# A change to a kernel

A Trainium2 kernel in Tile for eight cores. Each change is traced through the code before it is run; then its result is given, and at the end why.

## The inputs

From the reference program:

~~~python
kernel_name = 'mk_conv_preact_d2_conv_nchw256_r2_dc9fe8'
~~~

The reference program's inputs, by name, type and shape, before any split over the cores:

~~~text
x: bfloat16 [2, 128, 128, 128]
L0_conv_Wa: bfloat16 [128, 128]
L0_conv_ba: bfloat16 [128]
L0_conv_Wb: bfloat16 [128, 128]
L0_conv_bb: bfloat16 [128]
L0_conv_Wg: bfloat16 [128, 128]
L0_conv_bg: bfloat16 [128]
L0_conv_Wo: bfloat16 [128, 128]
L0_conv_bo: bfloat16 [128]
L1_conv_w_off: bfloat16 [18, 128, 3, 3]
L1_conv_b_off: bfloat16 [18]
L1_conv_w_def: bfloat16 [128, 128, 3, 3]
~~~

## The kernel

This version passes the check below.

~~~python
from concourse import bass, mybir
from concourse.kernels.custom_comms.operand import get_peer_info
from concourse.libnrt import ArmIdentity
from concourse.masks import make_identity
BF = mybir.dt.bfloat16
F32 = mybir.dt.float32
ACT = mybir.ActivationFunctionType
ALU = mybir.AluOpType
H = 128
W = 128
C = 128
CL = 16
RQ = 32
RS = RQ + 6
ZW = 138
NBX = 22
NB = 23
BYS = [(0, 3), (3, 8)]
GB = [(e - a) * NB - 1 for a, e in BYS]
GP = [(e - a) * NB + (e - a) * NB % 2 for a, e in BYS]
ZPB = NB + 1 + 128
NCLS = 24
WIN = 120
MTN = [12, 8]
MTS = 153
RAD = 2
EPS = 1e-5
THRESH = 2.0
I32 = mybir.dt.int32
F16 = mybir.dt.float16
NARM = 128
XS = 84
PIECES = [(i, i + 1) for i in range(8)]
PA = {ArmIdentity(k, n=NARM).logical: ArmIdentity(k, n=NARM).pa for k in range(NARM)}
def input_shard_spec():
    return {"x": (None, ("core_a", "core_b", "hbm"), None, None)}
def kernel(tc, ins, outs):
    nc = tc.nc
    x = ins["x"]
    out = outs[0]
    with (
        tc.sbuf_pool(name="const", bufs=1) as const,
        tc.sbuf_pool(name="keep", bufs=1) as keep,
        tc.psum_pool(name="psum", bufs=1) as psum,
    ):
        def ps_f(name):
            return psum.tile([128, 512], F32, name=name, tag="f", bufs=5)
        def ps_t(name):
            return psum.tile([128, 1024], BF, name=name, tag="t", bufs=3)
        stage0 = tc.sbuf_pool(name="stage0", bufs=1)
        s0 = stage0.__enter__()
        xin = s0.tile([128, 2, CL, W], BF, name="xin")
        for g in range(4):
            for b in range(2):
                nc.sync.dma_start(
                    out=xin[:, b, 4 * g:4 * g + 4, :],
                    in_=x[b, 4 * g:4 * g + 4, :, :].rearrange("c h w -> h c w"),
                )
        wts = const.tile([128, 4, 128], BF, name="wts")
        bias = const.tile([128, 3], BF, name="bias")
        bbc = const.tile([128, 128], BF, name="bbc")
        boff = const.tile([1, 18], BF, name="boff")
        w18 = s0.tile([18, C, 9], BF, name="w18")
        wdn = s0.tile([128, C, 9], BF, name="wdn")
        for i, n in enumerate(["Wa", "Wg", "Wb"]):
            nc.scalar.dma_start(out=wts[:, i, :], in_=ins["L0_conv_" + n][:, :])
        for i, n in enumerate(["ba", "bg", "bo"]):
            nc.scalar.dma_start(out=bias[:, i:i + 1], in_=ins["L0_conv_" + n][:].unsqueeze(1))
        nc.scalar.dma_start(out=bbc[:], in_=ins["L0_conv_bb"][:].partition_broadcast(128))
        nc.scalar.dma_start(out=wts[:, 3, :], in_=ins["L0_conv_Wo"][:, :])
        nc.sync.dma_start(out=w18[:], in_=ins["L1_conv_w_off"][:, :, :, :].rearrange("j c a b -> j c (a b)"))
        nc.sync.dma_start(out=boff[:], in_=ins["L1_conv_b_off"][:].unsqueeze(0))
        nc.sync.dma_start(out=wdn[:], in_=ins["L1_conv_w_def"][:, :, :, :].rearrange("o c a b -> o c (a b)"))
        ident = const.tile([128, 128], BF, name="ident")
        make_identity(nc, ident[:])
        ones = const.tile([128, 128], F32, name="ones")
        nc.vector.memset(ones[:], 1.0 / 128.0)
        warm = const.tile([128, 1], BF, name="warm")
        nc.vector.memset(warm[:], 0.0)
        nc.scalar.activation(warm[:], warm[:], ACT.Sigmoid)
        mts = [keep.tile([128, NCLS * MTS + 8], BF, name="mt%d" % i) for i in range(3)]
        nc.vector.memset(mts[0][:], 0.0)
        e0 = const.tile([128, 128], BF, name="e0")
        nc.vector.memset(e0[:], 0.0)
        nc.vector.memset(e0[0:1, :], 1.0)
        z = keep.tile([128, 40, ZW], BF, name="z")
        zp = [keep.tile([128, 24, ZPB], BF, name="zp%d" % i) for i in range(2)]
        x1c = keep.tile([128, RQ, W], BF, name="x1c")
        osb = x1c
        x1t = keep.tile([128, 3 + 2 * H + 3, CL], BF, name="x1t")
        far = const.tile([128, 2], F32, name="far")
        nc.gpsimd.memset(far[:], 0.0)
        fars = const.tile([128, 8, 2], F32, name="fars")
        dcol = const.tile([128, 5], F32, name="dcol")
        mhalf = const.tile([128, 8], F32, name="mhalf")
        nc.gpsimd.memset(mhalf[:], -0.5)
        for d in range(5):
            nc.gpsimd.memset(dcol[:, d:d + 1], float(RAD - d))
        nc.gpsimd.memset(x1t[:, 0:3, :], 0.0)
        nc.gpsimd.memset(x1t[:, 259:262, :], 0.0)
        zd = tc.dram_tile([RS, ZW, C], BF, name="zd")
        zero = s0.tile([RS, 7 * C], BF, name="zero")
        recv = s0.tile([128, 8, RS * CL], BF, name="recv")
        ssend = const.tile([128, 8, 6, 4], F32, name="ssend")
        srecv = const.tile([128, 8, 24], F32, name="srecv")
        emask = const.tile([128, 32], F32, name="emask")
        expand = const.tile([128, 32, 4], F32, name="expand")
        brow = const.tile([128, NCLS, 18], BF, name="brow")
        stat1 = const.tile([128, 8, 2], F32, name="stat1")
        stat2 = const.tile([128, 8, 2], F32, name="stat2")
        sc1 = const.tile([128, 2, 8], F32, name="sc1")
        sc2 = const.tile([128, 2, 8], F32, name="sc2")
        with tc.sbuf_pool(name="l0", bufs=2) as l0:
            gms = {}
            def comb_a(mv, u0, n, eng=nc.gpsimd):
                me, va = mv[:, u0:u0 + n, 0], mv[:, u0:u0 + n, 1]
                sq = l0.tile([128, 8], F32, name="sq")
                eng.tensor_tensor(sq[:, 0:n], me, me, op=ALU.mult)
                eng.tensor_tensor(va, sq[:, 0:n], va, op=ALU.add)
                ps = ps_t("pst")[:].bitcast(F32)
                nc.tensor.matmul(ps[:, 0:2 * n], lhsT=ones[:], rhs=mv[:, u0:u0 + n, :].rearrange("p n s -> p (n s)"), start=True, stop=True)
                gms[u0] = ps
            def comb_b(u0, n, sc, negmean, eng=nc.gpsimd):
                gm = l0.tile([128, 16], F32, name="gm")
                if eng is nc.vector:
                    nc.vector.tensor_copy(gm[:, 0:2 * n], gms[u0][:, 0:2 * n])
                else:
                    nc.scalar.activation(gm[:, 0:2 * n], gms[u0][:, 0:2 * n], ACT.Copy)
                gv = gm[:, 0:2 * n].rearrange("p (n s) -> p n s", s=2)
                sq = l0.tile([128, 8], F32, name="sq")
                nm = l0.tile([128, 8], F32, name="nm")
                eng.tensor_tensor(sq[:, 0:n], gv[:, :, 0], gv[:, :, 0], op=ALU.mult)
                eng.tensor_tensor(sq[:, 0:n], gv[:, :, 1], sq[:, 0:n], op=ALU.subtract)
                if negmean:
                    eng.tensor_scalar(sc[:, 1, u0:u0 + n], gv[:, :, 0], -1.0, None, op0=ALU.mult)
                    return eng.tensor_scalar(sc[:, 0, u0:u0 + n], sq[:, 0:n], 0.0, EPS, op0=ALU.max, op1=ALU.add)
                eng.tensor_scalar(sq[:, 0:n], sq[:, 0:n], 0.0, EPS, op0=ALU.max, op1=ALU.add)
                eng.tensor_scalar(nm[:, 0:n], gv[:, :, 0], -1.0, None, op0=ALU.mult)
                nc.gpsimd.tensor_tensor(sc[:, 0, u0:u0 + n], sq[:, 0:n], mhalf[:, 0:n], op=ALU.pow)
                return nc.gpsimd.tensor_tensor(sc[:, 1, u0:u0 + n], nm[:, 0:n], sc[:, 0, u0:u0 + n], op=ALU.mult)
            def xu(u):
                return xin[:, u % 2, 4 * (u // 2):4 * (u // 2) + 4, :]
            def stats1(u):
                bs = l0.tile([128, 6], F32, name="bs")
                nc.vector.bn_stats(bs[:], xu(u).rearrange("p c w -> p (c w)"))
                nc.vector.bn_aggr(stat1[:, u, :], bs[:])
            live = {}
            def stage_a(u):
                ptr = ps_t("ptr")
                for j in range(4):
                    nc.tensor.transpose(ptr[:, j * 128:(j + 1) * 128], xu(u)[:, j, :], ident[:])
                pT = l0.tile([128, 512], BF, name="pT")
                nc.vector.tensor_scalar(pT[:], ptr[:, 0:512], sc1[:, 0, u:u + 1], sc1[:, 1, u:u + 1], op0=ALU.mult, op1=ALU.add)
                live[u] = [pT]
            def stage_b(u):
                pT, = live[u]
                pa = ps_f("pa")
                nc.tensor.matmul(pa[:], lhsT=wts[:, 0, :], rhs=pT[:], start=True, stop=True)
                pb = ps_f("pb")
                for j in range(4):
                    nc.tensor.matmul(pb[:, j * 128:(j + 1) * 128], lhsT=pT[:, j * 128:(j + 1) * 128], rhs=wts[:, 2, :], start=True, stop=True)
                pg = ps_f("pg")
                nc.tensor.matmul(pg[:], lhsT=wts[:, 1, :], rhs=pT[:], start=True, stop=True)
                aT = l0.tile([128, 512], BF, name="aT")
                nc.scalar.activation(aT[:], pa[:], ACT.Identity, bias=bias[:, 0:1])
                bm = l0.tile([128, 4, 128], BF, name="bm")
                pbv = pb[:].rearrange("p (c l) -> p c l", c=4)
                if u % 2:
                    nc.scalar.activation(bm[:], pbv, ACT.Copy)
                else:
                    nc.vector.tensor_tensor(bm[:], pbv, bbc[:].unsqueeze(1).to_broadcast([128, 4, 128]), op=ALU.add)
                gT = l0.tile([128, 512], BF, name="gT")
                nc.scalar.activation(gT[:], pg[:], ACT.Sigmoid, bias=bias[:, 1:2])
                live[u] = [aT, bm, gT]
            def stage_c(u):
                aT, bm, gT = live[u]
                pab = ps_f("pab")
                if u % 2:
                    nc.tensor.matmul(pab[:], lhsT=bbc[:], rhs=aT[:], start=True, stop=False)
                for j in range(4):
                    nc.tensor.matmul(pab[:, j * 128:(j + 1) * 128], lhsT=bm[:, j, :], rhs=aT[:, j * 128:(j + 1) * 128], start=(u % 2 == 0), stop=(j == 3 or u % 2 == 0))
                m = l0.tile([128, 512], BF, name="m")
                nc.vector.tensor_tensor(m[:], pab[:], gT[:], op=ALU.mult)
                live[u] = [m]
            def stage_d(u):
                m, = live.pop(u)
                b, g = u % 2, u // 2
                po = ps_f("po")
                nc.tensor.matmul(po[:], lhsT=wts[:, 3, :], rhs=m[:], start=True, stop=False)
                for j in range(4):
                    live["po"] = nc.tensor.matmul(po[:, j * 128:(j + 1) * 128], lhsT=xu(u)[:, j, :], rhs=ident[:], start=False, stop=(j == 3)).ins
                nc.scalar.activation(
                    x1t[:, 3 + 128 * b:131 + 128 * b, 4 * g:4 * g + 4].rearrange("p h c -> p c h"),
                    po[:].rearrange("p (c h) -> p c h", c=4), ACT.Identity, bias=bias[:, 2:3])
                bs2 = l0.tile([128, 6], F32, name="bs2")
                nc.vector.bn_stats(bs2[:], po[:])
                nc.vector.bn_aggr(stat2[:, u, :], bs2[:])
                eng = nc.vector if u >= 4 else nc.gpsimd
                eng.tensor_tensor(stat2[:, u, 0:1], stat2[:, u, 0:1], bias[:, 2:3], op=ALU.add)
            def warm_pe(n):
                pw = ps_f("warm")
                for i in range(n):
                    nc.tensor.matmul(pw[:], lhsT=ident[:], rhs=mts[0][:, 0:512], start=True, stop=True)
            def fill(u0, u1, eng=nc.gpsimd):
                g0, g1 = u0 // 2, u1 // 2
                for b in range(2):
                    live["fill"] = eng.tensor_copy(
                        ssend[:, 4 * b:4 * b + 4, 0:2, g0:g1],
                        sc2[:].rearrange("p s (g b) -> p b s g", b=2)[:, b, :, g0:g1].unsqueeze(1).to_broadcast([128, 4, 2, g1 - g0])).ins
            with tc.manual_schedule():
                stats1(0)
                comb_a(stat1, 0, 1, nc.vector)
                stats1(1)
                comb_a(stat1, 1, 1, nc.vector)
                comb_b(0, 1, sc1, False, nc.vector)
                stats1(2)
                comb_b(1, 1, sc1, False, nc.vector)
            for t in range(11):
                if t >= 2 and t - 2 < 8:
                    stage_c(t - 2)
                if t < 8:
                    stage_a(t)
                if t == 0:
                    stats1(3)
                    comb_a(stat1, 2, 2)
                    comb_b(2, 2, sc1, False)
                    stats1(4)
                    stats1(5)
                if 1 <= t < 9:
                    stage_b(t - 1)
                if t == 1:
                    stats1(6)
                    stats1(7)
                    comb_a(stat1, 4, 4)
                    with tc.issue_after(comb_b(4, 4, sc1, False).ins):
                        nc.gpsimd.memset(brow[:], 0.0)
                        nc.gpsimd.memset(z[:, :, 0:3], 0.0)
                        nc.gpsimd.memset(z[:, :, 131:ZW], 0.0)
                        nc.gpsimd.memset(z[:, RS:40, 3:131], 0.0)
                        for G in range(2):
                            nc.gpsimd.memset(zp[G][:, :, (BYS[G][1] - BYS[G][0] + 1) * NB:ZPB], 0.0)
                            nc.gpsimd.memset(zp[G][:, 0:12, 0:NB], 0.0)
                        for S in range(8):
                            b, q = S // 4, S % 4
                            nc.gpsimd.memset(ssend[:, S, 2, :], -1.0e30 if q == 0 else 0.0)
                            nc.gpsimd.memset(ssend[:, S, 3, :], -1.0e30 if q == 3 else 0.0)
                            nc.gpsimd.memset(ssend[:, S, 4, :], float(b))
                            nc.gpsimd.memset(ssend[:, S, 5, :], float(RQ * q))
                        nc.gpsimd.tensor_copy(emask[:], ident[:, 0:32])
                        nc.gpsimd.tensor_copy(expand[:], ident[:, 0:32].unsqueeze(2).to_broadcast([128, 32, 4]))
                        nc.gpsimd.memset(zero[:], 0.0)
                        nc.gpsimd.dma_start(out=zd[:, 0:3, :].rearrange("r w c -> r (w c)"), in_=zero[:, 0:3 * C])
                        nc.gpsimd.dma_start(out=zd[:, 131:ZW, :].rearrange("r w c -> r (w c)"), in_=zero[:])
                if t >= 3:
                    stage_d(t - 3)
                if t == 7:
                    comb_a(stat2, 0, 4)
                    comb_b(0, 4, sc2, True)
                    fill(0, 4)
                    with tc.issue_after(live["fill"]):
                        nc.gpsimd.memset(mts[1][:], 0.0)
                if t == 10:
                    with tc.issue_after(live["po"]):
                        warm_pe(6)
                    comb_a(stat2, 4, 4, nc.vector)
                    comb_b(4, 4, sc2, True, nc.vector)
            with tc.collective(replica_groups=[list(range(8))], shared_outs=[recv[:], srecv[:]], sems=2) as cc:
                xs = x1t[:, 0:38, :]
                src = bass.AP(tensor=xs.tensor, offset=xs.offset, ap=[list(xs.ap[0]), [32 * CL, 8], [1, RS * CL]])
                inc0 = cc.remote_dma_broadcast_einops(recv[:], src, remote_sem=cc.sems[0], rearrange="R p S f -> S p R f")
                fill(4, 8, nc.vector)
                inc1 = cc.remote_dma_broadcast_einops(
                    srecv[:], ssend[:].rearrange("p r h c -> p r (h c)"), remote_sem=cc.sems[1], rearrange="R p S f -> S p R f")
                woff0 = l0.tile([128, 9, 18], BF, name="woff0", bufs=1)
                pt = ps_t("pw")
                for k in range(9):
                    nc.tensor.transpose(pt[:, k * 18:(k + 1) * 18], w18[:, :, 8 - k], ident[0:18, 0:18])
                nc.scalar.activation(woff0[:].rearrange("c k j -> c (k j)"), pt[:, 0:162], ACT.Copy)
                wd0 = l0.tile([128, 9, 128], BF, name="wd0", bufs=1)
                for h in range(2):
                    pt = ps_t("pw")
                    n = 5 if h == 0 else 4
                    for k in range(n):
                        nc.tensor.transpose(pt[:, k * 128:(k + 1) * 128], wdn[:, :, h * 5 + k], ident[:])
                    nc.scalar.activation(wd0[:, h * 5:h * 5 + n, :].rearrange("c k o -> c (k o)"), pt[:, 0:n * 128], ACT.Copy)
                cc.wait_inc(cc.sems[0], inc0, acquire=[recv[:]])
                cc.wait_inc(cc.sems[1], inc1, acquire=[srecv[:]])
            seq = tc.manual_schedule()
            seq.__enter__()
            nc.gpsimd.tensor_copy(brow[0:1, :, :], boff[:].unsqueeze(1).to_broadcast([1, NCLS, 18]))
            rowt = s0.tile([128, RS, C], BF, name="rowt")
            ztok = s0.tile([128, RS, C], BF, name="ztok")
            rv = recv[:].rearrange("p s (h c) -> p h s c", c=CL)
            sv = srecv[:].rearrange("p s (r g) -> p r s g", g=4)
            nm3 = s0.tile([128, 3, 8, 4, 4], BF, name="nm3")
            groups = [(0, 8), (8, 16), (16, 24), (24, 32), (32, RS)]
            pzs = {}
            def center(gi):
                r0, r1 = groups[gi]
                for a, e, row in ((r0, min(r1, 3), 1), (max(r0, 3), min(r1, 35), 0), (max(r0, 35), r1, 2)):
                    if a < e:
                        nc.vector.tensor_tensor(
                            rowt[:, a:e, :].rearrange("p h (s c) -> p h s c", s=8), rv[:, a:e, :, :],
                            nm3[:, row, :, :, :].rearrange("p s g j -> p s (g j)").unsqueeze(1).to_broadcast([128, e - a, 8, CL]), op=ALU.add)
            def ztrans(gi):
                r0, r1 = groups[gi]
                pz = ps_t("pzt")[:] if gi < 2 else ps_f("pz")[:].bitcast(BF)
                for r in range(r0, r1):
                    nc.tensor.transpose(pz[:, (r - r0) * 128:(r - r0 + 1) * 128], rowt[:, r, :], ident[:])
                pzs[gi] = (pz[:, 0:(r1 - r0) * 128].rearrange("p (r w) -> p r w", w=128))
            def zrows(a, e, eng):
                gi = a // 8
                dst, src = z[:, a:e, 3:131], pzs[gi][:, a - 8 * gi:e - 8 * gi, :]
                if eng == "a":
                    nc.scalar.activation(dst, src, ACT.Relu)
                else:
                    nc.vector.tensor_scalar(dst, src, 0.0, None, op0=ALU.max)
            def resid(gi):
                r0, r1 = groups[gi]
                a, e = max(r0, 3), min(r1, 35)
                nc.vector.tensor_scalar(x1c[:, a - 3:e - 3, :], pzs[gi][:, a - r0:e - r0, :], cst[:, 1:2], None, op0=ALU.subtract)
            def tokens(r0, r1):
                nc.vector.tensor_scalar(ztok[:, r0:r1, :], rowt[:, r0:r1, :], 0.0, None, op0=ALU.max)
                nc.sync.dma_start(out=zd[r0:r1, 3:131, :].rearrange("r w c -> w r c"), in_=ztok[:, r0:r1, :])
            zt = z[:, 0:1, 0:1]
            def zview(row, ap):
                return bass.AP(tensor=zt.tensor, offset=zt.offset + row, ap=[list(zt.ap[0])] + ap)
            def phase_copy(G, yph, eng):
                b0, b1 = BYS[G][0] + (yph < 2), BYS[G][1] + 1
                n = b1 - b0
                j0 = (b0 - BYS[G][0]) * NB
                dst = zp[G][:, yph * 6:yph * 6 + 6, j0:j0 + n * NB].rearrange("p x (y j) -> p x y j", j=NB)
                src = zview((4 * b0 + yph) * ZW, [[1, 6], [4 * ZW, n], [6, NB]])
                if eng == "a":
                    nc.scalar.activation(dst, src, ACT.Copy)
                elif eng == "v":
                    nc.vector.tensor_copy(dst, src)
                else:
                    nc.gpsimd.tensor_copy(dst, src)
            woff = const.tile([128, 9, 18], BF, name="woff")
            wd = const.tile([128, 9, 128], BF, name="wd")
            hats = [keep.tile([128, 5, NCLS, 9, 2], BF, name="hat%d" % i) for i in range(2)]
            ttr = [keep.tile([128, 432], F32, name="ttr%d" % i) for i in range(2)]
            pos = [None, None]
            def offsets(G):
                po = ps_f("poff")
                pos[G] = po
                nc.tensor.matmul(po[:, 0:432], lhsT=e0[:], rhs=brow[:].rearrange("p c j -> p (c j)"), start=True, stop=False)
                pv = po[:, 0:432].rearrange("p (y x j) -> p y x j", y=4, x=6)
                for ry in range(-1, 5):
                    for rx in range(-1, 7):
                        y0, y1 = max(ry - 1, 0), min(ry + 1, 3) + 1
                        x0, x1 = max(rx - 1, 0), min(rx + 1, 5) + 1
                        wv = woff[:].rearrange("c (a b) j -> c a b j", a=3)[:, y0 - ry + 1:y1 - ry + 1, x0 - rx + 1:x1 - rx + 1, :]
                        sy, sx = 3 + ry, 3 + rx
                        st = (sy // 4) * NB + sx // 6
                        lhs = zp[G][:, (sy % 4) * 6 + sx % 6, st:st + 128]
                        nc.tensor.matmul(pv[:, y0:y1, x0:x1, :], lhsT=lhs, rhs=wv, start=False, stop=(ry == 4 and rx == 6))
            tts = {}
            def make_hat(G, d):
                if d == 0:
                    tts[G] = s0.tile([128, 5, 432], F16, name="tt") if G == 0 else l1.tile([128, 5, 432], F16, name="tt", tag="S")
                tt = ttr[G][:] if d == RAD else tts[G][:, d, :]
                nc.scalar.activation(tt, pos[G][:, 0:432], ACT.Abs, bias=dcol[:, d:d + 1])
                hv = hats[G][:].rearrange("p d c k a -> p d (c k a)")
                nc.vector.tensor_scalar(hv[:, d, :], tt, 1.0, -1.0, op0=ALU.min, op1=ALU.add)
            def far_max(G):
                nc.vector.tensor_reduce(far[0:GB[G], G:G + 1], ttr[G][0:GB[G], :], axis=mybir.AxisListType.X, op=ALU.max)
            def products(G, k, eng):
                hat = hats[G]
                mt = mts[k % 3]
                gb = GB[G]
                hv = hat[0:gb, :, :, k, :].rearrange("p d c a -> p c d a")
                hy = hv[:, :, :, 0:1].to_broadcast([gb, NCLS, 5, 5])
                hx = hv[:, :, :, 1].unsqueeze(2).to_broadcast([gb, NCLS, 5, 5])
                d0 = mt[0:gb, 26:27]
                o = bass.AP(tensor=d0.tensor, offset=d0.offset, ap=[list(d0.ap[0]), [MTS, NCLS], [12, 5], [1, 5]])
                eng.tensor_tensor(o, hy, hx, op=ALU.mult)
            nmv = sv[:, 1, :, :].unsqueeze(3).to_broadcast([128, 8, 4, 4])
            nc.vector.tensor_copy(nm3[:, 0, :, :, :], nmv)
            for r in (1, 2):
                nc.gpsimd.tensor_tensor(nm3[:, r, :, :, :], nmv, sv[:, 1 + r, :, :].unsqueeze(3).to_broadcast([128, 8, 4, 4]), op=ALU.add)
            center(1)
            center(0)
            sm = const.tile([128, 2, 8, 4], F32, name="sm")
            nc.vector.tensor_tensor(
                sm[:], sv[:, 0:2, :, :], emask[:].rearrange("p (s g) -> p s g", g=4).unsqueeze(1).to_broadcast([128, 2, 8, 4]), op=ALU.mult)
            sr = const.tile([128, 2], F32, name="sr")
            nc.vector.tensor_reduce(sr[:], sm[:].rearrange("p r s g -> p r (s g)"), axis=mybir.AxisListType.X, op=ALU.add)
            for gi in range(2, 5):
                center(gi)
            warm_pe(5)
            ztrans(1)
            ztrans(0)
            pst = ps_t("pst2")[:].bitcast(F32)
            nc.tensor.matmul(pst[:, 0:2], lhsT=expand[:].rearrange("p s j -> p (s j)"), rhs=sr[:], start=True, stop=True)
            cst = const.tile([128, 2], F32, name="cst")
            ztrans(2)
            ztrans(3)
            ztrans(4)
            zrows(8, 16, "a")
            zrows(0, 8, "a")
            nc.vector.tensor_copy(cst[:], pst[:, 0:2])
            nc.gpsimd.tensor_tensor(cst[:, 0:1], cst[:, 0:1], mhalf[:, 0:1], op=ALU.pow)
            nc.gpsimd.memset(mts[2][:], 0.0)
            for yph, eng in ((2, "v"), (3, "a"), (0, "v"), (1, "v")):
                phase_copy(0, yph, eng)
            nc.vector.tensor_scalar(woff[:], woff0[:], cst[:, 0:1], None, op0=ALU.mult)
            zrows(16, 24, "a")
            tokens(0, 14)
            zrows(24, 32, "a")
            tokens(14, 26)
            zrows(32, RS, "a")
            phase_copy(1, 0, "a")
            tokens(26, RS)
            offsets(0)
            resid(0)
            for yph, eng in ((2, "v"), (3, "g"), (1, "g")):
                phase_copy(1, yph, eng)
            resid(1)
            for d in range(5):
                make_hat(0, d)
                if d == 1:
                    resid(2)
            for k in range(3):
                products(0, k, nc.gpsimd if k % 2 else nc.vector)
                if k == 0:
                    resid(3)
                    resid(4)
            offsets(1)
            nc.vector.tensor_scalar(wd[:], wd0[:], cst[:, 0:1], None, op0=ALU.mult)
        stage0.__exit__(None, None, None)
        with tc.sbuf_pool(name="l1", bufs=2, reuse_waits="tile") as l1:
            msb = [l1.tile([WIN, 216, GP[i]], BF, name="msb%d" % i, bufs=1) for i in range(2)]
            def mt_group(G, k, h, eng):
                ky, kx = k // 3, k % 3
                off = (2 - ky) * 12 + 2 - kx
                mt = mts[k % 3]
                gb, gp = GB[G], GP[G]
                n = MTN[G]
                ptr = ps_f("pmf")[:].bitcast(BF) if G == 0 and h % 2 else ps_t("pm")
                for i in range(n):
                    c = n * h + i
                    st = 26 + c * MTS - ((c // 6 + 2) * 12 + c % 6 + 2) + off
                    nc.tensor.transpose(ptr[:, i * gp:i * gp + gb], mt[:, st:st + 128], ident[:, 0:gb])
                c0 = k * NCLS + n * h
                dst = msb[G][:, c0:c0 + n, 0:gb]
                src = ptr[0:WIN, 0:n * gp].rearrange("p (c b) -> p c b", c=n)[:, :, 0:gb]
                if eng == "a":
                    nc.scalar.activation(dst, src, ACT.Copy)
                else:
                    nc.vector.tensor_copy(dst, src)
            xws = {}
            def window(by):
                xw = l1.tile([WIN, NBX, 128], BF, name="xw", bufs=5)
                for r in range(10):
                    zs = zd[4 * by + r:4 * by + r + 1, 0:12, :]
                    src = bass.AP(tensor=zs.tensor, offset=zs.offset, ap=[[C, 12], [6 * C, NBX], [1, C]])
                    nc.sync.dma_start(out=xw[12 * r:12 * r + 12, :, :], in_=src)
                xws[by] = xw
            Ss = {}
            def samp(by, bx, eng):
                G = 0 if by < BYS[0][1] else 1
                byl = by - BYS[G][0]
                if bx == 0:
                    Ss[by] = l1.tile([128, 36, W], BF, name="S", tag="S")
                sp = ps_f("sp")
                last = bx + 2 == NBX
                wx = 8 if last else 12
                rhs = [msb[G][:, :, byl * NB + bx + i] for i in range(2)]
                if last:
                    spv = sp[:, 0:288].rearrange("p (m x) -> p m x", x=8)
                    r2 = msb[G][:].rearrange("p (m x) b -> p m x b", x=6)[:, :, 0:2, byl * NB + bx + 1]
                    mms = [(spv[:, :, 0:6], rhs[0].rearrange("p (m x) -> p m x", x=6)), (spv[:, :, 6:8], r2)]
                    src = spv
                else:
                    mms = [(sp[:, i * 216:(i + 1) * 216], rhs[i]) for i in range(2)]
                    src = sp[:, 0:432].rearrange("p (i m x) -> p m i x", i=2, x=6)
                for i, (o, r) in enumerate(mms):
                    nc.tensor.matmul(o, lhsT=xws[by][:, bx + i, :], rhs=r, start=True, stop=True)
                dst = Ss[by][:, :, 6 * bx:6 * bx + wx]
                if not last:
                    dst = dst.rearrange("p m (i x) -> p m i x", i=2)
                if eng == "a":
                    nc.scalar.activation(dst, src, ACT.Copy)
                else:
                    nc.vector.tensor_copy(dst, src)
            pws = {}
            def wdef(by, k, x0=0, x1=W):
                if k == 0:
                    pws[by, x0] = ps_f("pwd")
                n = x1 - x0
                pw = pws[by, x0][:, 0:4 * n]
                nc.tensor.matmul(pw, lhsT=wd[:, k, :], rhs=Ss[by][:, 4 * k:4 * k + 4, x0:x1], start=(k == 0), stop=(k == 8))
                if k == 8:
                    o = osb[:, 4 * by:4 * by + 4, x0:x1]
                    nc.vector.tensor_tensor(o, pw.rearrange("p (y x) -> p y x", y=4), x1c[:, 4 * by:4 * by + 4, x0:x1], op=ALU.add)
            for by in range(5):
                window(by)
            stg = [tc.dram_tile([8, 128, 4 * (p1 - p0) * W], BF, name="stg%d" % i)[:, :, :] for i, (p0, p1) in enumerate(PIECES[:-2])]
            stg += [zp[i][:].rearrange("p a b -> p (a b)")[:, 0:8 * 4 * W - 4 * W].rearrange("p (q f) -> q p f", q=7) for i in range(2)]
            outv = out[:, :, :, :].rearrange("b o (q r) w -> b q o r w", q=4)
            with tc.collective(replica_groups=[list(range(8))], shared_outs=stg[:-2] + [zp[0][:], zp[1][:], fars[:]], sems=len(PIECES) + 1) as cc:
                def ship(i):
                    p0, p1 = PIECES[i]
                    r0, r1 = 4 * p0, 4 * p1
                    for arm in tc.SwitchCoreId(engines=[mybir.EngineType.Pool, mybir.EngineType.SP], n=NARM):
                        rank = arm.logical % 8
                        base = arm.logical - rank
                        src = osb[:, r0:r1, :].rearrange("p r w -> p (r w)")
                        if rank:
                            peer = get_peer_info(PA[arm.logical], PA[base])
                            cc.remote_dma(stg[i][rank - 1, :, :], src, remote_sem=cc.sems[i], pid=peer.peer_pid,
                                          routing_id=peer.peer_routing_id, dma_engine_mask=peer.peer_dma_mask)
                        else:
                            if i == 0:
                                cc.wait_entry_barrier(synchronizes=[])
                            inc = sum(bin(get_peer_info(PA[base + r], PA[base]).peer_dma_mask).count("1") for r in range(1, 8))
                            cc.wait_inc(cc.sems[i], inc, acquire=[zp[i - len(PIECES) + 2][:] if i >= len(PIECES) - 2 else stg[i]])
                            nc.sync.dma_start(out=outv[0, 0, :, r0:r1, :].rearrange("o r w -> o (r w)"), in_=src)
                            for b, q0, s0_ in ((0, 1, 0), (1, 0, 3)):
                                dst = outv[b, q0:4, :, r0:r1, :].rearrange("q o r w -> q o (r w)")
                                land = stg[i][s0_:s0_ + 4 - q0, :, :]
                                if i >= len(PIECES) - 2:
                                    dst, land = dst.rearrange("q o f -> o q f"), land.rearrange("q o f -> o q f")
                                nc.sync.dma_start(out=dst, in_=land)
                for k in range(9):
                    for h in range(2):
                        mt_group(0, k, h, "av"[h])
                    if k + 3 < 9:
                        products(0, k + 3, nc.gpsimd if k % 2 == 0 else nc.vector)
                    if k in (4, 7):
                        make_hat(1, k // 6)
                fill = []
                for k in range(9):
                    fill += [lambda k=k, h=h: mt_group(1, k, h, "vav"[h]) for h in range(3)]
                    if k + 3 < 9:
                        fill += [lambda k=k: products(1, k + 3, nc.gpsimd)]
                n = NBX // 2
                done = 0
                def ship_after(by):
                    for j, (p0, p1) in enumerate(PIECES):
                        if p1 == by + 1:
                            ship(j)
                for by in range(8):
                    for i in range(n):
                        samp(by, 2 * i, ("v" if i % 4 == 3 else "a") if by in (1, 2) else ("va"[i % 2]))
                        if by == 0 and i in (0, 2, 4):
                            make_hat(1, 2 + i // 2)
                        if by == 0 and i == 5:
                            for k in range(3):
                                products(1, k, nc.gpsimd if k % 2 else nc.vector)
                        if by == 1 and i in (1, 4):
                            far_max(i // 4)
                        want = min(len(fill), max(0, (by - 1) * n + i - 1) * len(fill) // (2 * n - 5))
                        while done < want:
                            fill[done]()
                            done += 1
                        if by == 7:
                            for k in range(2 * i - 2, 2 * i):
                                if 0 <= k < 9:
                                    wdef(6, k)
                            if i == 6:
                                ship_after(6)
                            if i == 9:
                                for k in range(3):
                                    wdef(7, k, 0, XS)
                        elif by >= 1 and i >= 2:
                            wdef(by - 1, i - 2)
                    if by == 7:
                        for k in range(3, 9):
                            wdef(7, k, 0, XS)
                        for k in range(9):
                            wdef(7, k, XS, W)
                        ship_after(7)
                    else:
                        if by < 3:
                            window(by + 5)
                        if by >= 1:
                            ship_after(by - 1)
                    if by == 2:
                        inc = cc.remote_dma_broadcast_einops(
                            fars[:], far[:], remote_sem=cc.sems[len(PIECES)], repeat="R p f -> S p R f")
                    if by == 5:
                        cc.wait_inc(cc.sems[len(PIECES)], inc, acquire=[fars[:]])
                        fm = const.tile([128, 2], F32, name="fm")
                        nc.vector.tensor_reduce(fm[:, 0:1], fars[:].rearrange("p r g -> p (r g)"), axis=mybir.AxisListType.X, op=ALU.max)
                        nc.vector.tensor_scalar(fm[:, 1:2], fm[:, 0:1], THRESH, None, op0=ALU.is_gt)
                    if by == 6:
                        pf = ps_f("pf")
                        nc.tensor.matmul(pf[:, 0:1], lhsT=ones[:], rhs=fm[:, 1:2], start=True, stop=True)
                        flag = const.tile([128, 1], I32, name="flag")
                        nc.vector.tensor_scalar(flag[:], pf[:, 0:1], 0.0, None, op0=ALU.is_gt)
                seq.__exit__(None, None, None)
        trip = nc.values_load(flag[0:1, 0:1], min_val=0, max_val=1)
        with tc.If(trip > 0):
            with tc.sbuf_pool(name="fb", bufs=1) as fb:
                xg = tc.dram_tile([8, 128, (6 + 2 * H) * CL], BF, name="xg")
                tok = tc.dram_tile([2 * H * W, C], BF, name="tok")
                og = tc.dram_tile([8, 128, RQ * W], BF, name="og")
                with tc.collective(replica_groups=[list(range(8))], shared_outs=[xg[:, :, :]], sems=1) as cc:
                    inc = cc.remote_dma_broadcast_einops(
                        xg[:, :, :], x1t[:].rearrange("p h c -> p (h c)"), remote_sem=cc.sems[0], repeat="R p f -> S R p f")
                    cc.wait_inc(cc.sems[0], inc, acquire=[xg[:, :, :]])
                nmf = fb.tile([128, 8, 4, 4], F32, name="nmf")
                nc.vector.tensor_copy(nmf[:], srecv[:].rearrange("p s (r g) -> p r s g", g=4)[:, 1, :, :].unsqueeze(3).to_broadcast([128, 8, 4, 4]))
                nmr = nmf[:].rearrange("p s g j -> p (s g j)")
                tokv = tok[:, :].rearrange("(r w) c -> w r c", w=W)
                for ch in range(16):
                    r0 = 16 * ch
                    t1 = fb.tile([128, 8, 16 * CL], BF, name="t1", bufs=2)
                    nc.sync.dma_start(out=t1[:], in_=xg[:, :, (3 + r0) * CL:(19 + r0) * CL].rearrange("r p f -> p r f"))
                    t2 = fb.tile([128, 16, C], BF, name="t2", bufs=2)
                    nc.vector.tensor_copy(t2[:].rearrange("p h (s c) -> p h s c", s=8), t1[:].rearrange("p s (h c) -> p h s c", c=CL))
                    t3 = fb.tile([128, 16, C], BF, name="t3", bufs=2)
                    nc.vector.tensor_tensor(t3[:], t2[:], nmr.unsqueeze(1).to_broadcast([128, 16, C]), op=ALU.add)
                    nc.vector.tensor_scalar(t3[:], t3[:], 0.0, None, op0=ALU.max)
                    nc.sync.dma_start(out=tokv[:, r0:r0 + 16, :], in_=t3[:])
                off = fb.tile([128, 2, RQ, 9], F32, name="off")
                for y in range(RQ):
                    po = ps_f("po2")
                    nc.tensor.matmul(po[:, 0:18], lhsT=e0[:], rhs=brow[:, 0, :], start=True, stop=False)
                    for k in range(9):
                        ky, kx = k // 3, k % 3
                        nc.tensor.matmul(po[:, 0:18], lhsT=z[:, 2 + y + ky, 2 + kx:130 + kx], rhs=woff[:, 8 - k, :], start=False, stop=(k == 8))
                    nc.vector.tensor_copy(off[:, :, y, :], po[:, 0:18].rearrange("p (k a) -> p a k", a=2))
                def flat(t):
                    return t[:].rearrange("p a y k -> p (a y k)")
                def ft(name, dt=F32):
                    return fb.tile([128, 2, RQ, 9], dt, name=name)
                bi, base = ft("bi", I32), ft("base")
                nc.gpsimd.iota(bi[:, 0, :, :].rearrange("p y (i j) -> p y i j", i=3), pattern=[[1, RQ], [1, 3], [0, 3]], base=-1, channel_multiplier=0)
                nc.gpsimd.iota(bi[:, 1, :, :].rearrange("p y (i j) -> p y i j", i=3), pattern=[[0, RQ], [0, 3], [1, 3]], base=-1, channel_multiplier=1)
                nc.vector.tensor_copy(flat(base), flat(bi))
                nc.vector.tensor_scalar(base[:, 0, :, :], base[:, 0, :, :], srecv[:, 0, 20:21], None, op0=ALU.add)
                pos, fl, gt, fr = ft("pos"), ft("fl"), ft("gt"), ft("fr")
                nc.vector.tensor_tensor(flat(pos), flat(off), flat(base), op=ALU.add)
                nc.vector.tensor_scalar(flat(pos), flat(pos), -200.0, 400.0, op0=ALU.max, op1=ALU.min)
                nc.vector.tensor_copy(flat(bi), flat(pos))
                nc.vector.tensor_copy(flat(fl), flat(bi))
                nc.vector.tensor_tensor(flat(gt), flat(fl), flat(pos), op=ALU.is_gt)
                nc.vector.tensor_tensor(flat(fl), flat(fl), flat(gt), op=ALU.subtract)
                nc.vector.tensor_tensor(flat(fr), flat(pos), flat(fl), op=ALU.subtract)
                wgt, idx, inr = [], [], []
                for c in range(2):
                    ic, wc, nr, v = ft("ic%d" % c), ft("wc%d" % c), ft("nr%d" % c), ft("v%d" % c)
                    nc.vector.tensor_scalar(flat(ic), flat(fl), float(c), None, op0=ALU.add)
                    if c:
                        nc.vector.tensor_copy(flat(wc), flat(fr))
                    else:
                        nc.vector.tensor_scalar(flat(wc), flat(fr), -1.0, 1.0, op0=ALU.mult, op1=ALU.add)
                    for lo_, hi_, src, dst in ((0.0, 127.0, ic, wc), (-float(RAD), float(RAD), None, nr)):
                        if src is None:
                            src = v
                            nc.vector.tensor_tensor(flat(v), flat(ic), flat(base), op=ALU.subtract)
                            nc.vector.tensor_scalar(flat(dst), flat(src), lo_, None, op0=ALU.is_ge)
                        else:
                            nc.vector.tensor_scalar(flat(gt), flat(src), lo_, None, op0=ALU.is_ge)
                            nc.vector.tensor_tensor(flat(dst), flat(dst), flat(gt), op=ALU.mult)
                        nc.vector.tensor_scalar(flat(gt), flat(src), hi_, None, op0=ALU.is_le)
                        nc.vector.tensor_tensor(flat(dst), flat(dst), flat(gt), op=ALU.mult)
                    nc.vector.tensor_scalar(flat(ic), flat(ic), 0.0, 127.0, op0=ALU.max, op1=ALU.min)
                    wgt.append(wc)
                    idx.append(ic)
                    inr.append(nr)
                cw = fb.tile([128, 4, RQ, 9], F32, name="cw")
                ci = fb.tile([128, 4, RQ, 9], I32, name="ci")
                cf = fb.tile([128, RQ, 9], F32, name="cf")
                bof = fb.tile([128, 1], F32, name="bof")
                nc.vector.tensor_scalar(bof[:], srecv[:, 0, 16:17], float(H * W), None, op0=ALU.mult)
                for cy in range(2):
                    for cx in range(2):
                        c = 2 * cy + cx
                        nc.vector.tensor_tensor(cf[:], inr[cy][:, 0, :, :], inr[cx][:, 1, :, :], op=ALU.mult)
                        nc.vector.tensor_scalar(cf[:], cf[:], -1.0, 1.0, op0=ALU.mult, op1=ALU.add)
                        nc.vector.tensor_tensor(cw[:, c, :, :], wgt[cy][:, 0, :, :], wgt[cx][:, 1, :, :], op=ALU.mult)
                        nc.vector.tensor_tensor(cw[:, c, :, :], cw[:, c, :, :], cf[:], op=ALU.mult)
                        nc.vector.scalar_tensor_tensor(cf[:], idx[cy][:, 0, :, :], float(W), idx[cx][:, 1, :, :], op0=ALU.mult, op1=ALU.add)
                        nc.vector.tensor_scalar(cf[:], cf[:], bof[:, 0:1], None, op0=ALU.add)
                        nc.vector.tensor_copy(ci[:, c, :, :], cf[:])
                for y in range(RQ):
                    acc = fb.tile([128, 9, C], F32, name="acc", bufs=2)
                    nc.vector.memset(acc[:], 0.0)
                    for k in range(9):
                        for c in range(4):
                            gat = fb.tile([128, C], BF, name="gat", bufs=4)
                            nc.gpsimd.indirect_dma_start(
                                out=gat[:], out_offset=None, in_=tok[:, :],
                                in_offset=bass.IndirectOffsetOnAxis(ap=ci[:, c, y, k:k + 1], axis=0))
                            nc.vector.scalar_tensor_tensor(acc[:, k, :], gat[:], cw[:, c, y, k:k + 1], acc[:, k, :], op0=ALU.mult, op1=ALU.add)
                    accb = fb.tile([128, 9, C], BF, name="accb", bufs=2)
                    nc.vector.tensor_copy(accb[:], acc[:])
                    accT = fb.tile([128, 9, W], BF, name="accT", bufs=2)
                    for k0, k1 in ((0, 8), (8, 9)):
                        pt = ps_t("pt2")
                        for k in range(k0, k1):
                            nc.tensor.transpose(pt[:, (k - k0) * 128:(k - k0 + 1) * 128], accb[:, k, :], ident[:])
                        nc.vector.tensor_copy(accT[:, k0:k1, :].rearrange("p k w -> p (k w)"), pt[:, 0:(k1 - k0) * 128])
                    pw = ps_f("pw2")
                    for k in range(9):
                        nc.tensor.matmul(pw[:, 0:W], lhsT=wd[:, k, :], rhs=accT[:, k, :], start=(k == 0), stop=(k == 8))
                    nc.vector.tensor_tensor(osb[:, y, :], pw[:, 0:W], osb[:, y, :], op=ALU.add)
                with tc.collective(replica_groups=[list(range(8))], shared_outs=[og[:, :, :]], sems=1) as cc:
                    inc = cc.remote_dma_broadcast_einops(
                        og[:, :, :], osb[:].rearrange("p r w -> p (r w)"), remote_sem=cc.sems[0], repeat="R p f -> S R p f")
                    cc.wait_inc(cc.sems[0], inc, acquire=[og[:, :, :]])
                for b in range(2):
                    nc.sync.dma_start(out=out[b, :, :, :].rearrange("o (q r) w -> q o (r w)", q=4), in_=og[4 * b:4 * b + 4, :, :])
~~~

## The check

Each version is built for the chip and then run in the instruction-level simulator with its race detector on. The run must end, and the outputs must be finite and agree with the reference within bounds. A version can fail by a data race, a semaphore race, a deadlock, NaN or inf, wrong values, a read of memory that it has not written, or a refusal by the build. The simulator fills memory that was never written with NaN and refuses most reads of bytes that still belong to an earlier tile. Tile gives a tile its slot at its first write; tiles of one tag take their slots in the order in which the code first writes them, while other ready work may be reordered; a deadlock over slots is found when the kernel is built.

## Change 1, to the kernel above

~~~diff
--- before.py
+++ after.py
@@ -81,8 +81,6 @@
         mts = [keep.tile([128, NCLS * MTS + 8], BF, name="mt%d" % i) for i in range(3)]
         nc.vector.memset(mts[0][:], 0.0)
         e0 = const.tile([128, 128], BF, name="e0")
-        nc.vector.memset(e0[:], 0.0)
-        nc.vector.memset(e0[0:1, :], 1.0)
         z = keep.tile([128, 40, ZW], BF, name="z")
         zp = [keep.tile([128, 24, ZPB], BF, name="zp%d" % i) for i in range(2)]
         x1c = keep.tile([128, RQ, W], BF, name="x1c")
@@ -114,13 +112,25 @@
             gms = {}
             def comb_a(mv, u0, n, eng=nc.gpsimd):
                 me, va = mv[:, u0:u0 + n, 0], mv[:, u0:u0 + n, 1]
-                sq = l0.tile([128, 8], F32, name="sq")
-                eng.tensor_tensor(sq[:, 0:n], me, me, op=ALU.mult)
-                eng.tensor_tensor(va, sq[:, 0:n], va, op=ALU.add)
+                if n == 1:
+                    nc.vector.scalar_tensor_tensor(va, me, me, va, op0=ALU.mult, op1=ALU.add)
+                else:
+                    sq = l0.tile([128, 8], F32, name="sq")
+                    eng.tensor_tensor(sq[:, 0:n], me, me, op=ALU.mult)
+                    eng.tensor_tensor(va, sq[:, 0:n], va, op=ALU.add)
                 ps = ps_t("pst")[:].bitcast(F32)
                 nc.tensor.matmul(ps[:, 0:2 * n], lhsT=ones[:], rhs=mv[:, u0:u0 + n, :].rearrange("p n s -> p (n s)"), start=True, stop=True)
                 gms[u0] = ps
             def comb_b(u0, n, sc, negmean, eng=nc.gpsimd):
+                if n == 1:
+                    nm = l0.tile([128, 8], F32, name="nm")
+                    sq = l0.tile([128, 8], F32, name="sq")
+                    gp = gms[u0]
+                    nc.vector.tensor_scalar(nm[:, 0:1], gp[:, 0:1], -1.0, None, op0=ALU.mult)
+                    nc.vector.scalar_tensor_tensor(sq[:, 0:1], gp[:, 0:1], nm[:, 0:1], gp[:, 1:2], op0=ALU.mult, op1=ALU.add)
+                    nc.vector.tensor_scalar(sq[:, 0:1], sq[:, 0:1], 0.0, EPS, op0=ALU.max, op1=ALU.add)
+                    nc.gpsimd.tensor_tensor(sc[:, 0, u0:u0 + 1], sq[:, 0:1], mhalf[:, 0:1], op=ALU.pow)
+                    return nc.gpsimd.tensor_tensor(sc[:, 1, u0:u0 + 1], nm[:, 0:1], sc[:, 0, u0:u0 + 1], op=ALU.mult)
                 gm = l0.tile([128, 16], F32, name="gm")
                 if eng is nc.vector:
                     nc.vector.tensor_copy(gm[:, 0:2 * n], gms[u0][:, 0:2 * n])
@@ -209,30 +219,34 @@
                         sc2[:].rearrange("p s (g b) -> p b s g", b=2)[:, b, :, g0:g1].unsqueeze(1).to_broadcast([128, 4, 2, g1 - g0])).ins
             with tc.manual_schedule():
                 stats1(0)
-                comb_a(stat1, 0, 1, nc.vector)
+                comb_a(stat1, 0, 1)
                 stats1(1)
-                comb_a(stat1, 1, 1, nc.vector)
-                comb_b(0, 1, sc1, False, nc.vector)
+                warm_pe(2)
+                comb_a(stat1, 1, 1)
+                comb_b(0, 1, sc1, False)
+                warm_pe(2)
                 stats1(2)
-                comb_b(1, 1, sc1, False, nc.vector)
+                comb_b(1, 1, sc1, False)
+                stats1(3)
+                comb_a(stat1, 2, 2)
+                stats1(4)
+                comb_b(2, 2, sc1, False)
+                stats1(5)
+                stats1(6)
+                stats1(7)
+                comb_a(stat1, 4, 4)
+                stat_end = comb_b(4, 4, sc1, False).ins
             for t in range(11):
                 if t >= 2 and t - 2 < 8:
                     stage_c(t - 2)
                 if t < 8:
                     stage_a(t)
-                if t == 0:
-                    stats1(3)
-                    comb_a(stat1, 2, 2)
-                    comb_b(2, 2, sc1, False)
-                    stats1(4)
-                    stats1(5)
                 if 1 <= t < 9:
                     stage_b(t - 1)
                 if t == 1:
-                    stats1(6)
-                    stats1(7)
-                    comb_a(stat1, 4, 4)
-                    with tc.issue_after(comb_b(4, 4, sc1, False).ins):
+                    with tc.issue_after(stat_end):
+                        nc.gpsimd.memset(e0[:], 0.0)
+                        nc.gpsimd.memset(e0[0:1, :], 1.0)
                         nc.gpsimd.memset(brow[:], 0.0)
                         nc.gpsimd.memset(z[:, :, 0:3], 0.0)
                         nc.gpsimd.memset(z[:, :, 131:ZW], 0.0)
~~~

### Trace

1. The diff in order:
 - Both `e0` vector memsets go from the setup.
 - `comb_a` with `n == 1` becomes one `scalar_tensor_tensor` on `stat1` (SBUF), without an `sq` tile.
 - `comb_b` with `n == 1` gets a branch that reads `gp = gms[u0]` (PSUM, tag "t") directly and writes `nm`, `sq` and `sc1`.
 - The manual-schedule block gains two `warm_pe(2)` calls (tag "f") and all the remaining statistics, ending in `stat_end`.
 - The statistics at `t == 0` and `t == 1` go.
 - The gpsimd fill block now hangs on `stat_end` and writes `e0` first.

2. Does `e0` still get its bytes before its first read? The new lines are `nc.gpsimd.memset(e0[:], 0.0)` and `nc.gpsimd.memset(e0[0:1, :], 1.0)`. The readers are `offsets(G)` with `lhsT=e0[:]`, much later, and the fallback. Both writes precede the readers in program order under the same name, so Tile makes the matmuls wait. The two overlapping memsets are a tracked write-after-write pair on one engine, and a memset of SBUF is legal on GpSimd. Closed.

3. Is the new `comb_a` line legal? It is `scalar_tensor_tensor(va, me, me, va, op0=ALU.mult, op1=ALU.add)`. The argument order can be read from the fallback's `scalar_tensor_tensor(acc, gat, cw, acc, ...)`: out, in0, scalar, in1. For u=0, `me` is `stat1[:, 0:1, 0]` and `va` is `stat1[:, 0:1, 1]`, each [128, 1] fp32 in SBUF starting at partition 0. The result is mean*mean + var, in place on one element. The SBUF inputs share a start quadrant. The producer `bn_aggr(stat1[:, u, :], bs[:])` is an earlier tracked write. Closed by shapes and placement.

4. Do the "t" slots suffice in the manual block? There are three. The first writes come in the order pst(0), pst(1), pst(2), pst(4). The matmul for pst(4) needs a slot; pst(0) was last read by the vector lines of `comb_b(0, ...)`, which stand earlier and depend only on pst(0). The first `ptr` needs a slot next, and the reads of pst(1) in `comb_b(1, ...)` also stand earlier. For a middle trip, `comb_b(2, 2, ...)` frees pst(2) by its ACT copy. No cycle.

5. The `sq` tag has two buffers in `l0`. Its users in first-write order are comb_b(0), comb_b(1), comb_a(2,2), comb_b(2,2), comb_a(4,4), comb_b(4,4). The third tile waits for the `pow` of comb_b(0) on GpSimd, which is ahead of it on the same queue and whose input comes from earlier vector work. The `nm` tag has four users, freed by the final `mult` of each group; `gm` has two users. In the new branch the `nm` write precedes the `sq` write on the vector engine, and neither waits for later work. Closed.

6. Do the `warm_pe(2)` calls read written bytes? They read `ident` (from `make_identity`) and `mts[0][:, 0:512]` (set by the retained `nc.vector.memset(mts[0][:], 0.0)`). Each takes one "f" slot of five and writes 512 fp32, one bank. Each matmul uses `start=True`, and nothing reads the result. Closed.

7. Could the hoisted statistics block the queue? `stats1(7)` needs only `xin`, which the sync DMAs load. `comb_a(stat1, 2, 2)` and `comb_a(stat1, 4, 4)` default to GpSimd on SBUF operands. `comb_b` with n of 2 or 4 and `eng=nc.gpsimd` first copies PSUM with `nc.scalar.activation(gm...)`, so GpSimd never touches PSUM. `stat_end` is a GpSimd instruction traced before the fill block, so the edge points backwards. The last `sc1` columns, 4 to 7, are written before `stage_a(4)` reads them. Closed.

8. The operands of the new `comb_b` branch come next. `gp` is `ps_t("pst")[:].bitcast(F32)`, a PSUM view. `nc.vector.tensor_scalar(nm[:, 0:1], gp[:, 0:1], -1.0, ...)` has one PSUM input, which is legal. Then comes `nc.vector.scalar_tensor_tensor(sq[:, 0:1], gp[:, 0:1], nm[:, 0:1], gp[:, 1:2], op0=ALU.mult, op1=ALU.add)`. By the argument order of step 3, in0 is `gp[:, 0:1]`, the scalar is `nm` in SBUF, and in1 is `gp[:, 1:2]`. Both tensor inputs therefore lie in PSUM.

9. Does an exception cover it? The Trainium skill's page on PSUM says a VectorE instruction may take at most one tensor input from PSUM, that a second is read as zeros without an error, and that pointer scalars do not count. Here the pointer scalar is `nm`, and the two PSUM operands are both tensor streams. The exempted match pairs are other instructions. The replaced code had copied `gm` to SBUF first, so its operations never had this shape. The line runs for u0=0 and u0=1.

10. What follows if the line is accepted? Intended: `sq` = E[x²] − mean². Under the chip's rule: `sq` = 0 − mean², clipped by `max 0.0` to 0, plus EPS = 1e-5. Then `pow` with −0.5 gives about 316 in `sc1[:, 0, 0]` and `sc1[:, 0, 1]`. Channels 0 to 3 of both images would be scaled far off, giving finite but wrong values. If a simulator fed both inputs faithfully, the arithmetic would match the old result. The printed lines do not say which of these a build check forestalls.

11. Everything else closes: the slots by step 4, `e0` by step 2, the engines by step 7. The one fault is the double PSUM input of step 8. It is certain on every schedule, since it is a property of one instruction. An operand rule of this kind is met at the earliest when the instruction is built, ahead of any run; wrong values come second, and a pass remains possible if neither the build nor the simulator holds to the rule. The forecast is a refusal by the build over that `scalar_tensor_tensor`.

Verdict before the run: the build refuses it (chance of passing: 27 in 100).

### Result

The version was refused by the build.

~~~text
ValueError: I-202: both tensor inputs of this Vector instruction are in PSUM, and the engine takes the second as zeros. Copy one of them to SBUF first
I-202 was traced at kernel.py:150
~~~

## Trying a fix

Steps 8 and 9 found this fault. I-202 at kernel.py:150 fits the `n == 1` line of `comb_b` whose tensor inputs are `gp[:, 0:1]` and `gp[:, 1:2]`. A repair must leave one; exchanging `nm` and `gp[:, 0:1]` does so without another instruction.

~~~diff
--- before.py
+++ after.py
@@ -128,5 +128,5 @@
                     gp = gms[u0]
                     nc.vector.tensor_scalar(nm[:, 0:1], gp[:, 0:1], -1.0, None, op0=ALU.mult)
-                    nc.vector.scalar_tensor_tensor(sq[:, 0:1], gp[:, 0:1], nm[:, 0:1], gp[:, 1:2], op0=ALU.mult, op1=ALU.add)
+                    nc.vector.scalar_tensor_tensor(sq[:, 0:1], nm[:, 0:1], gp[:, 0:1], gp[:, 1:2], op0=ALU.mult, op1=ALU.add)
                     nc.vector.tensor_scalar(sq[:, 0:1], sq[:, 0:1], 0.0, EPS, op0=ALU.max, op1=ALU.add)
                     nc.gpsimd.tensor_tensor(sc[:, 0, u0:u0 + 1], sq[:, 0:1], mhalf[:, 0:1], op=ALU.pow)
~~~

The product of `nm` and the mean commutes, so `sq` still gets E[x²] − mean². The tensor inputs are now `nm` in SBUF and `gp[:, 1:2]` in PSUM; `gp[:, 0:1]` becomes a pointer scalar, which does not count. Tags, slots and instruction count stay as traced. The new risk is a build or simulator that rejects a pointer scalar in PSUM, or a later fault in the hoisted statistics that the refusal hid. Both look small. Chance of passing: 88 in 100.

The patched version passed the check.

The pass confirms that the build and the simulator accept one PSUM tensor input beside a pointer scalar in PSUM; the patched version was not run on a chip. The patch cures the fault and gives up nothing of the change. "A repair must leave one" is too strict: at most one may remain. Copying `gp[:, 1:2]` to SBUF first would also do, for one more instruction.

## Why change 1 failed

A Vector instruction may take at most one tensor input from PSUM, and the second is read as zeros; pointer scalars do not count. The message states the first part, and the Trainium skill's page on PSUM states all of it. Before the change, `gm` was copied to SBUF ahead of every two-input operation in `comb_b`, which kept these lines within the rule.

On a chip. The build refuses this version, so no program exists and nothing reaches a chip.

The trace in hindsight. Steps 8 and 9 decided it: they quoted the operation, set the `nm` scalar aside and counted two PSUM tensors.

Step 5 miscounts. "`gm` has two users" is false: `comb_b(0, 4, sc2, True)` and `comb_b(4, 4, sc2, True, nc.vector)` use it too, so four. The `sq` list of six likewise leaves out both `comb_a` and both `comb_b` calls for `stat2`, so ten. The six are right for the manual block alone, and the slot conclusion there is unaffected.

The refusal settles the doubt left open in step 10, whether a build check exists. The values worked out in step 10 were not run.

To carry over. When a change lets a Vector operation read a matmul result directly where an SBUF copy stood, count the tensor inputs that lie in PSUM, leaving pointer scalars out: more than one is refused.
